# A change to a kernel

A Trainium2 kernel in raw Bass. Each change is traced through the code before it is run; then its result is given, and at the end why.

## The inputs

The reference program's inputs, by name, type and shape:

~~~text
x: float32 [32, 64, 1024]
cond_512: float32 [32, 128]
L0_cond_weights: float32 [4, 64, 64, 3]
L0_cond_biases: float32 [4, 64]
L0_cond_mod_w: float32 [4, 64, 128]
L0_cond_mod_b: float32 [4, 64]
L0_ffn_A: float32 [8, 16, 1024]
L0_ffn_B: float32 [8, 1024, 16]
L0_ffn_Wr: float32 [8, 1024]
L0_ffn_br: float32 [8]
L1_cond_weights: float32 [4, 64, 64, 3]
L1_cond_biases: float32 [4, 64]
L1_cond_mod_w: float32 [4, 64, 128]
L1_cond_mod_b: float32 [4, 64]
L1_ffn_gate: float32 [8, 16]
L1_ffn_kernel: float32 [1024, 1024]
L1_ffn_bias: float32 [1024]
L1_ffn_lora_A: float32 [16, 32, 1024]
L1_ffn_lora_B: float32 [16, 1024, 32]
L1_ffn_lora_A_shared: float32 [32, 1024]
L1_ffn_lora_B_shared: float32 [1024, 32]
L2_cond_weights: float32 [4, 64, 64, 3]
L2_cond_biases: float32 [4, 64]
L2_cond_mod_w: float32 [4, 64, 128]
L2_cond_mod_b: float32 [4, 64]
L2_ffn_base_W: float32 [1024, 1024]
L2_ffn_gate_W: float32 [28, 1024]
L2_ffn_lora_A: float32 [28, 8, 1024]
L2_ffn_lora_B: float32 [28, 1024, 8]
L3_cond_weights: float32 [4, 64, 64, 3]
L3_cond_biases: float32 [4, 64]
L3_cond_mod_w: float32 [4, 64, 128]
L3_cond_mod_b: float32 [4, 64]
L3_ffn_W: float32 [1024, 1024]
L3_ffn_b: float32 [1024]
L3_ffn_A: float32 [1024, 32]
L3_ffn_Bmat: float32 [32, 1024]
L3_ffn_LiMEs: float32 [8, 32]
~~~

## The kernel

This version passes the check below. Parts that the changes do not touch are left out, as marked.

~~~python
from contextlib import ExitStack
import concourse.bass as bass
from concourse import mybir
F32 = mybir.dt.float32
F32R = mybir.dt.float32r
U32 = mybir.dt.uint32
ACT = mybir.ActivationFunctionType
ALU = mybir.AluOpType
AX_X = mybir.AxisListType.X
RMAX = bass.bass_isa.ReduceOp.max
ds = bass.ds
LAYERS = 4
P = 128
B, C, L = 32, 64, 1024
# ... lines 15 to 22 left out
S0, G1, G2, G3, DS, CB, BT1, BT2, BT3, BX = range(10)
NMOD = 10
# ... lines 25 to 30 left out
ORDER = (14, 15) + tuple(range(14))
# ... lines 32 to 34 left out
def build(nc, a, out):
    ctx = ExitStack()
    with ctx:
# ... lines 38 to 124 left out
        mods = sb("mods", [P, NMOD, B])
        up_bias = sb("up_bias", [P, B, 12])
        mods_pair = sb("mods_pair", [P, 2, NMOD, 2])
# ... lines 128 to 178 left out
        names = """first_loaded prep_loaded style_loaded ident_ready conv_forms forms_T forms_out s_pe sq_ready d_pe
            var_ready std_ready bias_in bias_pe mods_ready pads_ready
            small_loaded narrow_pe wide_pe raw_act raw_dve shared_ready bias_row kernel_loaded kernel_act kernel_dve
            gate_loaded gate_ready mix_pe mix_act mix_stored mixed_loaded mixed_act mixed_dve base_act base_dve nat_ready
# ... lines 183 to 186 left out
            dve_mp dve_g dve_t dve_y dve_x dve_b dve_l dve_p dve_end dve_k dve_z dve_zt dve_o dve_e
# ... lines 188 to 202 left out
        def edge_count(l, g, step):
            return EDGE_OPS * (EDGE_SETS * l + g) + step
# ... lines 205 to 222 left out
        def load_cond_rest(eng, l):
            if l > 0:
                eng.wait_ge(s["dve_e"], edge_count(l, 0, 0))
# ... lines 226 to 241 left out
        def pool_load_edge(gp, l, g):
# ... lines 243 to 245 left out
            if not (l == 0 and g == 0):
                gp.wait_ge(s["dve_e"], edge_count(l, g - 1, 2))
# ... lines 248 to 260 left out
        def sp_shift_filter(sp, l, k, samples=(0, 1)):
# ... lines 262 to 272 left out
        def sp_step(sp, l, i, j, more, load_next):
# ... lines 274 to 279 left out
            if l == 0:
                sp_shift_filter(sp, l, n + 2, (1,))
                if load_next and j == 1:
                    load_kernel(sp, i + 2)
# ... lines 284 to 314 left out
        def act_filter_in(act, l, k, par):
# ... lines 316 to 318 left out
            for q in range(2):
                nc.scalar.activation(gu_hi[:, q], down_T[:], ACT.Copy,
                                     scale=mods_pair[:, par, G3, q:q + 1]).then_inc(s["act_g"], 1)
        def act_halves(act, l, k, par):
            act.wait_ge(s["pe_b"], pid(l, k) + 1)
            for q in range(2):
                nc.scalar.activation(fb_hi[:, q], halves_ps[:, q], ACT.Copy,
                                     scale=mods_pair[:, par, G2, q:q + 1]).then_inc(s["act_b"], 1)
        def act_split_x(act, l, k, par):
# ... lines 328 to 330 left out
            for q in range(2):
                nc.scalar.activation(x_hi[:, q, 1:M + 1], x_part(l, q), ACT.Copy,
                                     scale=mods_pair[:, par, S0, q:q + 1]).then_inc(s["act_x"], 1)
        def x_part(l, q):
            return x_in[:, q] if l > 0 else x_nat[:, q, 0:L - 1:2]
        def act_first(act, l, k, q, par):
            act.wait_ge(s["pe_p"], smp(l, k, q))
            nc.scalar.activation(xp_hi[:, q, 1:M + 1], ps[:, 3 + 2 * q, :], ACT.Identity,
                                 bias=mods_pair[:, par, BX, q:q + 1]).then_inc(s["act_p"], 1)
        def act_filter(act, l, k, par, samples=(0, 1)):
            act.wait_ge(s["pe_k"], pid(l, k) + 1)
            for q in samples:
                if not (l == 0 and is_zero(k)):
                    act.wait_ge(s["pe_y"], smp(l, k - 1, q))
                nc.scalar.activation(filt[q][:, :, 0, 0, :], filter_ps[:, q], ACT.Copy,
                                     scale=mods_pair[:, par, G1, q:q + 1]).then_inc(s["act_k"], 1)
        def act_y(act, l, k, q, par):
            act.wait_ge(s["pe_y"], smp(l, k, q))
            nc.scalar.activation(y_nat[q][:], ps[:, 6 + q, :], ACT.Identity, bias=mods_pair[:, par, CB, q:q + 1],
                                 scale=mods_pair[:, par, DS, q:q + 1]).then_inc(s["act_y"], 1)
# ... lines 351 to 476 left out
        def dve_prep_sq(dve, l):
# ... lines 478 to 482 left out
        def dve_prep_forms(dve, l):
# ... lines 484 to 496 left out
        def dve_prep_blurred(dve, l):
# ... lines 498 to 549 left out
        def dve_prep_lower(dve, l):
# ... lines 551 to 553 left out
            for w in range(2):
                last = v.tensor_tensor(first_lo[:, w, :], first_of[w], f(first_hi[:, w, :]), ALU.subtract)
            last.then_inc(s["forms_out"], 1)
        def dve_prep_s(dve, l):
            v = nc.vector
            dve.wait_ge(s["s_pe"], l + 1)
            for c in range(4):
                last = v.tensor_scalar(s_all[:, c], ps[:, 4, B * c:B * c + B], mod_b_col[:, c:c + 1], None, ALU.add)
            link(dve, last)
            v.tensor_tensor(s_sq[:], s_all[:], s_all[:], ALU.mult).then_inc(s["sq_ready"], 1)
        def dve_prep_var(dve, l):
            v = nc.vector
            dve.wait_ge(s["d_pe"], l + 1)
            v.tensor_scalar(var[:], ps[:, 4, 4 * B:8 * B].rearrange("p (c b) -> p c b", b=B), CONV_SCALE ** 2, DEMOD_EPS,
                            ALU.mult, ALU.add).then_inc(s["var_ready"], 1)
        def dve_prep_mods_s(dve, l):
            v = nc.vector
            v.tensor_copy(mods[:, S0], s_all[:, 0])
            v.tensor_scalar(mods[:, BT3], s_all[:, 3], bias_col[:, 2:3], None, ALU.mult)
            link(dve, v.tensor_scalar(mods[:, BT2], s_all[:, 2], bias_col[:, 1:2], 2.0, ALU.mult, ALU.mult))
            v.tensor_copy(bias_v[:, 1], mods[:, BT2]).then_inc(s["bias_in"], 1)
            link(dve, v.tensor_copy(up_bias[:], mods[:, BT2].unsqueeze(2).to_broadcast([P, B, 12])))
            v.tensor_scalar(up_bias[0:C, :, 0:1], up_bias[0:C, :, 0:1], 7.0 / 8.0, None, ALU.mult)
            link(dve, v.tensor_scalar(up_bias[C:P, :, 11:12], up_bias[C:P, :, 11:12], 7.0 / 8.0, None, ALU.mult))
        def dve_prep_mods(dve, l):
            v = nc.vector
            dve.wait_ge(s["std_ready"], l + 1)
            link(dve, v.reciprocal(d_all[:], std[:]))
            link(dve, v.tensor_tensor(newton[:], d_all[:], d_all[:], ALU.mult))
            link(dve, v.tensor_tensor(newton[:], newton[:], var[:], ALU.mult))
            link(dve, v.tensor_scalar(newton[:], newton[:], -0.5, 1.5, ALU.mult, ALU.add))
            link(dve, v.tensor_tensor(d_all[:], d_all[:], newton[:], ALU.mult))
            for m, x0, x1 in ((G1, d_all[:, 0], d_all[:, 1]), (G2, s_all[:, 1], s_all[:, 2]), (G3, d_all[:, 2], s_all[:, 3])):
                v.scalar_tensor_tensor(mods[:, m], x0, CONV_SCALE, x1, ALU.mult, ALU.mult)
            v.tensor_scalar(mods[:, DS], d_all[:, 3], CONV_SCALE, None, ALU.mult)
            v.tensor_scalar(mods[:, BT1], d_all[:, 1], bias_col[:, 0:1], None, ALU.mult)
            link(dve, v.tensor_tensor(newton[:, 0], var[:, 0], d_all[:, 0], ALU.mult))
            link(dve, v.tensor_scalar(mods[:, BX], newton[:, 0], bias_col[:, 0:1], 1.0 / CONV_SCALE, ALU.mult, ALU.mult))
        bias_cols = [ps[:, 4, (9 + n) * B:(10 + n) * B] for n in range(2)]
        def dve_prep_bias(dve, l):
            v = nc.vector
            dve.wait_ge(s["bias_pe"], 2 * l + 1)
            link(dve, v.tensor_tensor(bias_v[:, 0], bias_cols[0], mods[:, G3], ALU.mult))
            v.tensor_tensor(bias_v[:, 0], bias_v[:, 0], mods[:, BT3], ALU.add).then_inc(s["bias_in"], 1)
        def dve_prep_bias_out(dve, l):
            v = nc.vector
            dve.wait_ge(s["bias_pe"], 2 * l + 2)
            link(dve, v.tensor_tensor(mods[:, CB], bias_cols[1], mods[:, DS], ALU.mult))
            link(dve, v.tensor_scalar(mods[:, CB], mods[:, CB], bias_col[:, 3:4], None, ALU.add))
        def dve_prep_pads(dve, l):
            v = nc.vector
            for t, pad in ((e_x, 17), (e_h, 15), (e_z, 13), (e_z2, 11)):
# ... lines 606 to 613 stand in the diff
            nc.vector.tensor_copy(mods_pair[:, par], mods[:, :, ds(2 * k, 2)]).then_inc(s["dve_mp"], 1)
            dve.wait_ge(s["dve_mp"], pid(l, k) + 1)
        def dve_filter_in(dve, l, k, par):
            for q in range(2):
                dve.wait_ge(s["act_g"], smp(l, k, q))
                nc.vector.scalar_tensor_tensor(gu_lo[:, q], down_T[:], mods_pair[:, par, G3, q:q + 1], f(gu_hi[:, q]),
                                               ALU.mult, ALU.subtract).then_inc(s["dve_g"], 1)
        def dve_halves(dve, l, k, par):
            dve.wait_ge(s["act_b"], smp(l, k, 1))
            for q in range(2):
                nc.vector.scalar_tensor_tensor(fb_lo[:, q], halves_ps[:, q], mods_pair[:, par, G2, q:q + 1], f(fb_hi[:, q]),
                                               ALU.mult, ALU.subtract).then_inc(s["dve_b"], 1)
        def dve_split_x(dve, l, k, par, samples=(0, 1)):
            for q in samples:
                dve.wait_ge(s["act_x"], smp(l, k, q))
                nc.vector.scalar_tensor_tensor(x_lo[:, q, 1:M + 1], x_part(l, q), mods_pair[:, par, S0, q:q + 1],
                                               f(x_hi[:, q, 1:M + 1]), ALU.mult, ALU.subtract).then_inc(s["dve_x"], 1)
        def dve_first(dve, l, k, q, par):
            dve.wait_ge(s["act_p"], smp(l, k, q))
            nc.vector.scalar_tensor_tensor(xp_lo[:, q, 1:M + 1], ps[:, 3 + 2 * q, :], mods_pair[:, par, BX, q:q + 1],
                                           f(xp_hi[:, q, 1:M + 1]), ALU.add, ALU.subtract).then_inc(s["dve_l"], 1)
            dve.wait_ge(s["dve_l"], smp(l, k, q))
            b = ds(2 * k + q, 1)
            nc.vector.tensor_copy(xp_hi[0:C, q:q + 1, 1:M + 2:M], f(end_hi[:, b]))
            nc.vector.tensor_copy(xp_lo[0:C, q:q + 1, 1:M + 2:M], f(end_lo[:, b])).then_inc(s["dve_p"], 1)
        def dve_filter(dve, l, k, par, samples=(0, 1)):
            dve.wait_ge(s["act_k"], smp(l, k, samples[-1]))
            for q in samples:
                nc.vector.scalar_tensor_tensor(filt[q][:, :, 1, 0, :], filter_ps[:, q],
                                               mods_pair[:, par, G1, q:q + 1], f(filt[q][:, :, 0, 0, :]),
                                               ALU.mult, ALU.subtract).then_inc(s["dve_k"], 1)
        def dve_y(dve, l, g, k, q, par):
            dve.wait_ge(s["act_y"], smp(l, k, q))
            dve.wait_ge(s["dve_e"], edge_count(l, g, EDGE_OPS))
            ends = y_nat[q][:].rearrange("p (a b) -> p a b", b=2)[:, 0:M // 2:M // 2 - 1, :]
            nc.vector.tensor_copy(ends.unsqueeze(1), e_y[:, ds(2 * k + q, 1)]).then_inc(s["dve_y"], 1)
        def dve_edge(dve, l, g, stage_no):
            v = nc.vector
            b0, n = EDGE_GROUPS[g]
            def mod(m, rows, width):
                return mods[rows, m, b0:b0 + n].unsqueeze(2).to_broadcast([rows.stop - rows.start, n, width])
            def done(ins, step, wait=True):
                ins.then_inc(s["dve_e"], 1)
                if wait:
                    dve.wait_ge(s["dve_e"], edge_count(l, g, step))
            lo_r, all_r = slice(0, C), slice(0, P)
            if stage_no == 0:
                dve.wait_ge(s["e_loaded"], edge_loads(l, g))
                if not (l == 0 and g == 0):
                    dve.wait_ge(s["pe_e"], edge_stage(l, g, 0))
                m = mods[lo_r, S0, b0:b0 + n].unsqueeze(2).unsqueeze(3).to_broadcast([C, n, 2, 4])
                if l == 0:
# ... lines 666 to 710 left out
        def dve_step_0(dve, i, j, g_next, g_y):
# ... lines 712 to 714 left out
            if edges:
                dve_edge(dve, l, g_next, 0)
            dve_filter_in(dve, l, n + 2, j)
            dve_y(dve, l, g_y, n + 1, 0, 1 - j)
            if edges:
                dve_edge(dve, l, g_next, 1)
            dve_halves(dve, l, n + 2, j)
            if edges:
                dve_edge(dve, l, g_next, 2)
# ... lines 724 to 731 left out
            if edges:
                dve_edge(dve, l, g_next, 3)
            for q in range(2):
                dve_first(dve, l, n + 2, q, j)
            if edges:
                dve_edge(dve, l, g_next, 4)
            dve_add(dve, l, i, j)
        def dve_step(dve, l, i, j, more, one_more, g_next=None, g_y=None):
# ... lines 740 to 749 left out
            if edges:
                dve_edge(dve, l, g_next, 0)
# ... lines 752 to 756 left out
            if edges:
                dve_edge(dve, l, g_next, 1)
            if one_more:
                dve_y(dve, l, g_y, n + 1, 1, 1 - j)
            if more:
                dve_halves(dve, l, n + 2, j)
            if edges:
                dve_edge(dve, l, g_next, 2)
# ... lines 765 to 769 left out
            if more:
                dve_first(dve, l, n + 2, 0, j)
                if edges:
                    dve_edge(dve, l, g_next, 3)
                dve_first(dve, l, n + 2, 1, j)
                dve_filter(dve, l, n + 2, j)
            if edges:
                dve_edge(dve, l, g_next, 4)
# ... lines 778 to 781 left out
        def dve_drain_0(dve):
            l, m, i, n, g = 0, 1, GROUPS - 1, PAIRS - 2, EDGE_SETS - 1
            dve_prep_sq(dve, m)
            dve_prep_forms(dve, m)
            dve_y(dve, l, g, n + 1, 0, 1)
            dve_prep_blurred(dve, m)
            dve_y(dve, l, g, n + 1, 1, 1)
            dve_prep_s(dve, m)
            dve_route(dve, l, n)
            dve_prep_var(dve, m)
            dve_prep_mods_s(dve, m)
            dve_prep_mods(dve, m)
            dve_tail_in(dve, l, n)
            dve_prep_lower(dve, m)
            dve_prep_pads(dve, m)
            dve_mods_pair(dve, m, 0, 0)
            dve_edge(dve, m, 0, 0)
            dve_filter_in(dve, m, 0, 0)
            dve_route(dve, l, n + 1, 7)
            dve_prep_bias(dve, m)
            dve_edge(dve, m, 0, 1)
            dve_add(dve, l, i, 0)
            dve_tail_in(dve, l, n + 1)
            dve_prep_bias_out(dve, m)
            nc.vector.tensor_copy(mods_pair[:, 0, CB], mods[:, CB, 0:2])
            dve_split_x(dve, m, 0, 0)
            dve_halves(dve, m, 0, 0)
            dve_edge(dve, m, 0, 2)
            dve_mods_pair(dve, m, 1, 1)
            dve_filter_in(dve, m, 1, 1)
            dve_first(dve, m, 0, 0, 0)
            dve_add(dve, l, i, 1)
            dve_filter(dve, m, 0, 0)
            dve_edge(dve, m, 0, 3)
            dve_first(dve, m, 0, 1, 0)
            dve_edge(dve, m, 0, 4)
            dve_split_x(dve, m, 1, 1)
        def dve_drain(dve, l):
# ... lines 820 to 823 left out
            dve_prep_sq(dve, m)
            dve_y_lower(dve, l, n)
            dve_prep_forms(dve, m)
            dve_y(dve, l, g, n + 1, 0, 1)
            dve_prep_s(dve, m)
# ... lines 829 to 832 left out
            dve_prep_var(dve, m)
            dve_prep_blurred(dve, m)
            dve_prep_mods_s(dve, m)
            dve_prep_mods(dve, m)
            dve_tail_in(dve, l, n)
            dve_prep_lower(dve, m)
            dve_add(dve, l, i, 0)
            dve_prep_bias(dve, m)
            dve_y_lower(dve, l, n + 1)
            dve_prep_bias_out(dve, m)
            dve_prep_pads(dve, m)
            dve_mods_pair(dve, m, 0, 0)
            dve_edge(dve, m, 0, 0)
            dve_route(dve, l, n + 1)
            dve_filter_in(dve, m, 0, 0)
            dve_edge(dve, m, 0, 1)
            dve_split_x(dve, m, 0, 0)
            dve_halves(dve, m, 0, 0)
            dve_edge(dve, m, 0, 2)
            dve_first(dve, m, 0, 0, 0)
            dve_edge(dve, m, 0, 3)
            dve_first(dve, m, 0, 1, 0)
            dve_tail_in(dve, l, n + 1)
            dve_filter(dve, m, 0, 0)
            dve_edge(dve, m, 0, 4)
# ... lines 858 to 861 left out
        def dve_fill(dve, m):
            dve_halves(dve, m, 1, 1)
# ... lines 864 to 874 left out
            for q in range(2):
                dve_first(dve, m, 1, q, 1)
            if m == 3:
                dve_wide_3(dve)
        def mm3(out, st, mv, first, last, **kw):
            for t, (x0, x1) in enumerate(((0, 0), (1, 0), (0, 1))):
                ins = nc.tensor.matmul(out, st[x0], mv[x1], start=first and t == 0, stop=last and t == 2, **kw)
            return ins
        def pe_prep_modw(pe, l):
            tr = nc.tensor.transpose
            if l == 0:
                pe.wait_ge(s["ident_ready"], 2)
                pe.wait_ge(s["style_loaded"], 16)
            pe.wait_ge(*cond_loaded(l))
            pe.wait_ge(s["sq_forms"], l + 1)
            idc = ident[0:C, 0:C]
            for c in range(4):
                tr(ps[:, 2, C * c:C * c + C], mod_w_nat[:, c, :], idc)
                last = tr(ps[0:C, 2, C * (4 + c):C * (5 + c)], wsq_nat[:, c, :], idc)
            if l == 0:
                last = tr(ps[:, 4, 4 * C:4 * C + B], style_nat[:], ident[0:B, 0:B])
            last.then_inc(s["modw_T"], 1)
        def pe_prep_conv(pe, l):
            tr = nc.tensor.transpose
            pe.wait_ge(s["conv_forms"], l + 1)
            idc = ident[0:C, 0:C]
            for k in range(TAPS):
                tr(ps[0:C, 2, C * (3 + k):C * (4 + k)], tap(w_nat, 0, k)[0:C], idc)
                tr(ps[:, 2, C * k:C * k + C], down_nat[0:C, k].rearrange("p h c -> p (h c)"), idc)
                tr(ps[:, 3, P * k:P * k + P], mid_nat[:, k, :], ident[:])
            for w in range(2):
                tr(ps[:, 3 + 2 * w, 3 * P:4 * P], first_nat[:, 2 * w:2 * w + 2, :].rearrange("p h c -> p (h c)"), ident[:])
            for t in range(4):
                last = tr(ps[:, 5, C * t:C * t + C], up_nat[:, t].rearrange("p h c -> p (h c)"), ident[C:P, C:P])
            last.then_inc(s["forms_T"], 1)
        def pe_prep_s(pe, l):
            pe.wait_ge(s["modw_out"], l + 1)
            for c in range(4):
                last = nc.tensor.matmul(ps[:, 4, B * c:B * c + B], mod_w_T[:, c].rearrange("p h c -> p (h c)"), style_T[:],
                                        start=True, stop=True)
            last.then_inc(s["s_pe"], 1)
        def pe_prep_norms(pe, l):
            pe.wait_ge(s["sq_ready"], l + 1)
            for c in range(4):
                last = nc.tensor.matmul(ps[:, 4, B * (4 + c):B * (5 + c)], wsq_T[:, c].rearrange("p h c -> p (h c)"), s_sq[0:C, c],
                                        start=True, stop=True)
            last.then_inc(s["d_pe"], 1)
        def pe_prep_bias(pe, l, step):
            mm = nc.tensor.matmul
            pe.wait_ge(s["bias_in"], 2 * l + step + 1)
            pe.wait_ge(s["forms_hi"], l + 1)
            if step == 0:
                for k in range(TAPS):
                    last = mm(bias_cols[0], mid_T[:, k], bias_v[:, 1], start=k == 0, stop=k == 2)
            else:
                for h in range(2):
# ... lines 931 to 938 stand in the diff
            pe.wait_ge(s["dve_e"], edge_count(l, g, 2 * stage_no))
            if stage_no == 4:
                for h in range(2):
                    for k in range(TAPS):
                        rhs = e_z2[:, 0:n].rearrange("p b (e w) -> p b e w", e=2)[:, :, :, k + h:k + h + 3:2]
                        last = mm(ps[C * h:C * h + C, 7, 0:4 * n].rearrange("p (b e w) -> p b e w", b=n, e=2),
                                  down_T[:, k], rhs, start=k == 0, stop=k == 2)
            else:
                bank, rows, st, src, width = {
                    1: (2, P, [first_T[:, k].rearrange("p h c -> p (h c)") for k in range(3)], e_x, 7),
                    2: (4, P, [up_st[0:C, k].rearrange("p h c -> p (h c)") for k in range(3)], e_h, 6),
                    3: (7, P, [mid_T[:, k] for k in range(3)], e_z, 5)}[stage_no]
                for k in range(TAPS):
                    rhs = src[:, 0:n].rearrange("p b (e w) -> p b e w", e=2)[:, :, :, k:k + width]
                    last = mm(ps[0:rows, bank, 0:2 * n * width].rearrange("p (b e w) -> p b e w", b=n, e=2),
                              st[k], rhs, start=k == 0, stop=k == 2)
            last.then_inc(s["pe_e"], 1)
        halves_ps = ps[:, 2, :].rearrange("p (q t c) -> p q t c", q=2, c=C)
        filter_ps = ps[:, 4, :].rearrange("p (q t c) -> p q t c", q=2, c=C)
        def pe_halves(pe, l, k):
            pe.wait_ge(s["dve_g"], smp(l, k, 1))
            for t in range(2):
                last = mm3(halves_ps[:, :, t:t + TAPS, :], [m[:, t].rearrange("p h c -> p (h c)") for m in (mid_hi, mid_lo)],
                           [g[:] for g in (gu_hi, gu_lo)], t == 0, True, skip_group_check=True)
            last.then_inc(s["pe_b"], 1)
        def pe_first(pe, l, k, q):
            pe.wait_ge(s["dve_x"], smp(l, k, q))
            for w in range(2):
                last = mm3(ps[:, 3 + 2 * q, :], [t[:, w] for t in (first_hi, first_lo)],
                           [x[:, q, w:w + M] for x in (x_hi, x_lo)], w == 0, w == 1)
            last.then_inc(s["pe_p"], 1)
        def pe_filter(pe, l, k):
            pe.wait_ge(s["dve_b"], smp(l, k, 1))
            for n, (b0, u0) in enumerate(((1, 0), (0, 0), (1, 1), (0, 1), (1, 2))):
                last = mm3(filter_ps[:, :, u0:u0 + 2, :], [t[:, n:n + 2].rearrange("p t c -> p (t c)") for t in (up_hi, up_lo)],
                           [t[:, :, b0:b0 + 3:2, :] for t in (fb_hi, fb_lo)], n == 0, True, skip_group_check=True)
            last.then_inc(s["pe_k"], 1)
        def pe_conv(pe, l, k, q):
            pe.wait_ge(s["dve_p"], smp(l, k, q))
            pe.wait_ge(filt_shifted[q], 32 * (pid(l, k) + 1))
            for t in range(WIN):
                st = [filt[q][:, t, r].rearrange("p h c -> p (h c)") for r in range(2)]
                mv = [x[:, q, t:t + M] for x in (xp_hi, xp_lo)]
                last = mm3(ps[:, 6 + q, :], st, mv, t == 0, t == WIN - 1)
            last.then_inc(s["pe_y"], 1)
        def pe_transpose_y(pe, l, k, one_more, samples=(0, 1)):
            for q in samples:
                if one_more:
                    pe.wait_ge(s["dve_p"], smp(l, k + 1, q))
                pe.wait_ge(s["dve_y"], smp(l, k, q))
                for t in range(4):
                    last = nc.tensor.transpose(ps[:, 3 + 2 * q, P * t:P * t + P], y_nat[q][:, P * t:P * t + P], ident[:])
                last.then_inc(s["pe_t"], 1)
        def pe_step_0(pe, i, j, g_next):
# ... lines 993 to 996 left out
            if edges:
                pe_edge(pe, l, g_next, 1)
# ... lines 999 to 1003 left out
            if edges:
                pe.wait_ge(s["dve_e"], edge_count(l, g_next, 4))
                pe_halves(pe, l, n + 2)
                pe_edge(pe, l, g_next, 2)
                pe.wait_ge(s["dve_e"], edge_count(l, g_next, 6))
            pe.wait_ge(s["dve_k"], smp(l, n + 1, 1))
            pe_filter(pe, l, n + 2)
# ... lines 1011 to 1013 left out
            if edges:
                pe.wait_ge(s["act_y"], smp(l, n + 1, 1))
                pe_edge(pe, l, g_next, 3)
            pe_first(pe, l, n + 2, 0)
            pe_first(pe, l, n + 2, 1)
            if edges:
                pe_edge(pe, l, g_next, 4)
            pe_tail(pe, l, i, j)
            if edges:
                pe.wait_ge(s["dve_e"], edge_count(l, g_next, EDGE_OPS))
        def pe_step(pe, l, i, j, more, one_more, g_next=None, g_last=None):
# ... lines 1025 to 1035 left out
            if edges:
                pe_edge(pe, l, g_next, 1)
            if one_more:
                pe_conv(pe, l, n + 1, 1)
            if edges:
                pe.wait_ge(s["dve_e"], edge_count(l, g_next, 4))
            if more:
                pe_halves(pe, l, n + 2)
            if edges:
                pe_edge(pe, l, g_next, 2)
# ... lines 1046 to 1051 left out
            if more:
                pe_first(pe, l, n + 2, 0)
            if edges:
                pe_edge(pe, l, g_next, 3)
            if more:
                pe_first(pe, l, n + 2, 1)
            if edges:
                pe.wait_ge(s["dve_e"], edge_count(l, g_next, 6))
            if more:
                pe_filter(pe, l, n + 2)
            if edges:
                pe_edge(pe, l, g_next, 4)
            pe_project_T(pe, l, i, j)
            pe_ffn(pe, l, n, 1)
            if edges:
                pe.wait_ge(s["dve_e"], edge_count(l, g_next, EDGE_OPS))
            pe_tail(pe, l, i, j)
        def pe_enter(pe, m, between):
            pe.wait_ge(s["mods_ready"], m + 1)
            pe_edge(pe, m, 0, 1)
            pe.wait_ge(s["dve_e"], edge_count(m, 0, 4))
            pe_halves(pe, m, 0)
            pe_edge(pe, m, 0, 2)
            between()
            pe_first(pe, m, 0, 0)
            pe_edge(pe, m, 0, 3)
            pe_first(pe, m, 0, 1)
            pe.wait_ge(s["dve_e"], edge_count(m, 0, 6))
            pe_filter(pe, m, 0)
            pe_edge(pe, m, 0, 4)
        def pe_drain_0(pe):
# ... lines 1083 to 1085 left out
            pe_prep_modw(pe, m)
# ... lines 1087 to 1090 left out
            pe_prep_s(pe, m)
            pe_transpose_y(pe, l, n + 1, False)
            pe_prep_norms(pe, m)
            pe_project_T(pe, l, i, 0)
            pe.wait_ge(s["act_f"], whole_y(n + 1, 1))
            pe_prep_conv(pe, m)
            pe_project(pe, l, i, 1, 7)
            pe_tail(pe, l, i, 0)
            pe_prep_bias(pe, m, 0)
            pe.wait_ge(s["mods_ready"], m + 1)
            pe_edge(pe, m, 0, 1)
            pe_project_T(pe, l, i, 1)
            pe_prep_bias(pe, m, 1)
            pe.wait_ge(s["dve_e"], edge_count(m, 0, 4))
            pe_halves(pe, m, 0)
            pe.wait_ge(s["forms_out"], m + 1)
            pe_first(pe, m, 0, 0)
            pe_edge(pe, m, 0, 2)
            pe.wait_ge(s["dve_o"], pid(l, n + 1) + 1)
            pe_tail(pe, l, i, 1)
            pe.wait_ge(s["dve_e"], edge_count(m, 0, 6))
            pe_filter(pe, m, 0)
            pe_edge(pe, m, 0, 3)
            pe_first(pe, m, 0, 1)
            pe_edge(pe, m, 0, 4)
        def pe_drain(pe, l):
# ... lines 1117 to 1122 left out
            pe_prep_modw(pe, m)
            pe_conv(pe, l, n + 1, 1)
            pe_prep_s(pe, m)
# ... lines 1126 to 1128 left out
            pe_prep_norms(pe, m)
            pe.wait_ge(s["dve_o"], pid(l, n) + 1)
            pe_ffn(pe, l, n, 0)
            pe_prep_conv(pe, m)
# ... lines 1133 to 1137 left out
            pe_prep_bias(pe, m, 0)
            pe_prep_bias(pe, m, 1)
# ... lines 1140 to 1146 left out
        def pe_fill(pe, m):
# ... lines 1148 to 1153 left out
            pe.wait_ge(s["dve_e"], edge_count(m, 0, EDGE_OPS))
            pe_conv(pe, m, 0, 1)
            pe.wait_ge(s["dve_k"], smp(m, 0, 1))
            pe_filter(pe, m, 1)
# ... lines 1158 to 1161 left out
            pe_first(pe, m, 1, 0)
            pe_first(pe, m, 1, 1)
# ... lines 1164 to 1220 left out
        def load_kernel(sp, e):
            sp.wait_ge(s["kernel_dve"], 2 * e + 1)
            if is_zero(e):
                sp.wait_ge(s["forms_T"], 1)
            for h in range(2):
                sp.dma_start(kernel_in[:, h:KB:2], kernel_cols[h, e]).then_inc(s["kernel_loaded"], 16)
# ... lines 1227 to 1459 left out
        def mix_pe(pe, t):
            if t == 0:
                pe.wait_ge(s["gate_ready"], 1)
            pe.wait_ge(mix_loaded[t], 16)
            if t >= 2:
                pe.wait_ge(s["mix_act"], t - 1)
            for k in range(8):
                st = kb_cols(mix_in[0][:, L * t:L * t + L], k) if t < 4 else mix_in[1][:, P * (8 * (t - 4) + k):P * (8 * (t - 4) + k) + P]
                last = nc.tensor.matmul(ps[:, t % 2, 64 * k:64 * k + 64], st, gate_mat[:].rearrange("p c b -> p (c b)"),
                                        start=True, stop=True)
            last.then_inc(s["mix_pe"], 1)
        def mix_act(act, t):
            act.wait_ge(s["mix_pe"], t + 1)
            src = ps[:, t % 2, :].rearrange("p (k c b) -> p b k c", k=8, c=8)
            if t < 4:
                dst = mixed[0][:].rearrange("p b (k c r) -> p b k c r", k=KB, c=8)[:, :, :, :, t]
            else:
                dst = mixed[1][:].rearrange("p b (c s) -> p b s c", c=8)[:, :, 8 * (t - 4):8 * (t - 4) + 8, :]
            nc.scalar.activation(dst, src, ACT.Copy).then_inc(s["mix_act"], 1)
        def mix_store(sp):
            sp.wait_ge(s["mix_act"], 4)
            sp.dma_start(mixed_a_dram.rearrange("b p w -> p b w"), mixed[0][:]).then_inc(s["mix_stored"], 16)
            sp.wait_ge(s["mix_act"], 8)
# ... lines 1483 to 1521 left out
        def zc(l, n, step):
            return sum(PAIRS * x for x in Z_OPS[:l]) + Z_OPS[l] * n + step
# ... lines 1524 to 1542 left out
        def dve_route(dve, l, n, bank=0):
            v = nc.vector
            def done(ins, step):
                ins.then_inc(s["dve_z"], 1)
                dve.wait_ge(s["dve_z"], zc(l, n, step))
# ... lines 1548 to 1685 left out
        def dve_scan(dve, i, j, g_next, g_y):
# ... lines 1687 to 1689 left out
            if edges:
                dve_edge(dve, l, g_next, 0)
# ... lines 1692 to 1695 left out
            if edges:
                dve_edge(dve, l, g_next, 1)
            dve_scan_y(dve, n, 1, y_hi, y_lo)
            dve_halves(dve, l, n + 2, j)
            if edges:
                dve_edge(dve, l, g_next, 2)
            dve_first(dve, l, n + 2, 0, j)
# ... lines 1703 to 1707 left out
            if edges:
                dve_edge(dve, l, g_next, 3)
            dve_first(dve, l, n + 2, 1, j)
            if edges:
                dve_edge(dve, l, g_next, 4)
# ... lines 1713 to 1733 left out
        def pe_scan(pe, i, j, g_next, g_last):
# ... lines 1735 to 1739 left out
            if edges:
                pe_edge(pe, l, g_next, 1)
            else:
                pe_halves(pe, l, n + 2)
            pe_first(pe, l, n + 2, 0)
            pe_turn_w(pe, n + 2, j, raw[:, j, 0:M], j, 16 * (3 + i))
            pe_project_3(pe, n, y_hi, y_lo)
            if edges:
                pe.wait_ge(s["dve_e"], edge_count(l, g_next, 4))
                pe_halves(pe, l, n + 2)
                pe_edge(pe, l, g_next, 2)
                pe_conv(pe, l, n + 1, 1)
                pe.wait_ge(s["dve_e"], edge_count(l, g_next, 6))
            pe.wait_ge(s["dve_k"], smp(l, n + 1, 1))
            pe_filter(pe, l, n + 2)
            if g_last is not None:
                pe.wait_ge(s["dve_e"], edge_count(l, g_last, EDGE_OPS))
            if not edges:
                pe_conv(pe, l, n + 1, 1)
            pe_first(pe, l, n + 2, 1)
            if edges:
                pe.wait_ge(s["act_y"], smp(l, n + 1, 1))
                pe_edge(pe, l, g_next, 3)
                pe_edge(pe, l, g_next, 4)
# ... lines 1764 to 1961 left out
                            end = delta(p, b)
                        end.then_inc(s["fin_o"], 1)
                    mix(1)
                else:
                    last.then_inc(s["fin_f"], 1)
            for p in range(2, PAIRS):
                if p >= 4:
                    dense(p, 0)
                    if p == PAIRS - 1:
                        delta(p, 0).then_inc(s["fin_o"], 1)
                    dense(p, 1)
                pe.wait_ge(s["fin_z"], MIX_ORDER.index(ORDER[p] // 4) + 1)
                if p < PAIRS - 1:
                    delta(p, 0)
                delta(p, 1).then_inc(s["fin_o"], 1)
                if p in (2, 3):
                    mix(p)
        def final_sp(sp):
            def load_y(p):
                if p >= 4:
                    sp.wait_ge(s["fin_f"], p - 3)
                for r, t in enumerate(y_slot(p)):
                    sp.dma_start(f(t[:]).rearrange("p k c -> p (k c)"), y_dram[ORDER[p]][r]).then_inc(ring_loaded[p % 4], 16)
            def load_rest(p):
                if p >= 4:
                    sp.wait_ge(s["fin_x"], p - 3)
                sp.dma_start(res_ring[p % 4][:], xs_rows[ORDER[p]]).then_inc(rest_loaded[p % 4], 16)
            sp.wait_ge(s["pe_t"], smp(3, PAIRS - 1, 1))
            sp.wait_ge(s["spilled"], 32 * (SPILLED + 1))
            load_y(2)
            load_y(3)
            for p in range(4):
                load_rest(p)
            load_y(4)
            load_y(5)
            for p in range(PAIRS):
                sp.wait_ge(s["fin_x"], p + 1)
                sp.dma_start(out_rows[ORDER[p]], out_ring[p % 4][:]).then_inc(out_stored[p % 4], 16)
                if p + 4 < PAIRS:
                    load_rest(p + 4)
                if p + 6 < PAIRS:
                    load_y(p + 6)
            for t in range(4):
                sp.wait_ge(out_stored[t], 16 * 4)
        @block.sync
        def _(sp):
            load_cond_weights(sp, 0)
            load_cond_rest(sp, 0)
            sp_load_x(sp, 0, 0)
            load_adapters(sp)
            ffn_load(sp, 0)
# ... lines 2013 to 2021 stand in the diff
                    load_mixed_b(sp, 0)
                    load_kernel(sp, 1)
                if l + 1 < LAYERS:
                    ffn_load(sp, l + 1)
                if l == 3:
                    break
                with sp.Fori(0, GROUPS - 2) as i:
                    for j in range(2):
                        sp_step(sp, l, i, j, True, True)
                for j in range(2):
                    sp_step(sp, l, GROUPS - 2, j, True, j == 0)
                sp_drain(sp, l)
            for q in range(2):
                sp.wait_ge(stored[q], 16 * (GROUPS * 3 + 1))
            load_bmat(sp)
            with sp.Fori(0, GROUPS - 2) as i:
                for j in range(2):
                    sp_scan(sp, i, j, True, True)
            for j in range(2):
                sp_scan(sp, GROUPS - 2, j, j == 0, False)
            join_bias(sp)
            final_sp(sp)
        @block.gpsimd
        def _(gp):
            gp.memset(mid_nat[:], 0.0)
            gp.memset(ident[:], 0.0).then_inc(s["ident_ready"], 1)
            gp.wait_ge(s["ident_ready"], 1)
            gp.affine_select(out=ident[:], in_=ident[:], compare_op=ALU.not_equal, fill=1.0, base=0,
                             pattern=[[-1, P]], channel_multiplier=1).then_inc(s["ident_ready"], 1)
            for t in (up_hi, up_lo, end_hi, end_lo):
                gp.memset(f(t[:]), 0.0)
            for t in (xp_hi, xp_lo, filt[0], filt[1]):
                gp.memset(f(t[:]), 0.0)
            gp.memset(ones[:], 1.0)
            gp.memset(shared_b[:, :, 0:32], 0.0)
            gp.memset(z_sb[:], 0.0).then_inc(s["cleared"], 1)
            for l in range(LAYERS):
                pool_load_edge(gp, l, 0)
                if l + 1 < LAYERS:
                    load_cond_weights(gp, l + 1)
                for g in range(1, EDGE_SETS):
                    pool_load_edge(gp, l, g)
                if l + 1 < LAYERS:
                    load_cond_rest(gp, l + 1)
            load_limes(gp)
            final_pool(gp)
        @block.scalar
        def _(act):
            act.dma_start(style_nat[:], a["cond_512"]).then_inc(s["style_loaded"], 16)
            for q in range(2):
                act.sem_inc(stored[q], 16)
            act.sem_inc(s["spilled"], 32)
            load_gates(act)
            act_prep_modw(act, 0)
            act_root(act, 0)
            act_prep_conv(act, 0)
            act_filter_in(act, 0, 0, 0)
            act_split_x(act, 0, 0, 0)
# ... lines 2080 to 2093 stand in the diff
                act_y(act, 0, 0, q, 0)
            act_filter(act, 0, 1, 1)
            for q in range(2):
                act_first(act, 0, 1, q, 1)
            for half in range(2):
                split_kernel_act(act, 0, half)
            for l in range(LAYERS):
                if l > 0:
                    act_fill(act, l)
                with act.Fori(0, GROUPS - 1) as i:
                    for j in range(2):
                        if l == 3:
                            act_scan(act, i, j)
                        else:
                            act_step(act, l, i, j, True, True)
                if l + 1 < LAYERS:
                    act_drain(act, l)
            act_scan_out(act)
            final_act(act)
        @block.vector
# ... lines 2114 to 2119 stand in the diff
                    dve.wait_ge(s["cleared"], 1)
                part(dve, 0)
# ... lines 2122 to 2139 stand in the diff
            dve_narrow_0(dve)
            for q in range(2):
                dve_y(dve, 0, 0, 0, q, 0)
            dve_filter(dve, 0, 1, 1)
            for q in range(2):
                dve_first(dve, 0, 1, q, 1)
            for half in range(2):
                split_kernel_dve(dve, 0, half)
            for l in range(LAYERS):
                if l > 0:
                    dve_fill(dve, l)
                for i0, i1 in ((0, 3), (3, GROUPS - 1)):
                    for j in range(2):
                        dve_step(dve, l, i0, j, True, True, EDGE_STEPS[i0] if j == 0 else None, edge_set(2 * i0 + j + 1))
                    with dve.Fori(i0 + 1, i1) as i:
                        for j in range(2):
                            dve_step(dve, l, i, j, True, True, None, EDGE_STEPS[i0])
                if l + 1 < LAYERS:
                    dve_drain(dve, l)
            dve_scan_out(dve)
            final_dve(dve)
        @block.tensor
# ... lines 2162 to 2185 stand in the diff
            pe.wait_ge(s["dve_e"], edge_count(0, 0, EDGE_OPS))
            pe_narrow_0(pe)
            pe.wait_ge(s["dve_k"], smp(0, 0, 1))
            pe_filter(pe, 0, 1)
            pe.wait_ge(s["raw_dve"], part_count(0, 4))
            pe_conv(pe, 0, 0, 0)
            pe_conv(pe, 0, 0, 1)
            pe_first(pe, 0, 1, 0)
            pe_first(pe, 0, 1, 1)
            for l in range(LAYERS):
                if l > 0:
                    pe_fill(pe, l)
                for i0, i1 in ((0, 3), (3, GROUPS - 1)):
                    for j in range(2):
                        pe_step(pe, l, i0, j, True, True, EDGE_STEPS[i0] if j == 0 else None, EDGE_STEPS[i0] if j == 1 else None)
                    with pe.Fori(i0 + 1, i1) as i:
                        for j in range(2):
                            pe_step(pe, l, i, j, True, True)
                if l + 1 < LAYERS:
                    pe_drain(pe, l)
            final_pe(pe)
def kernel(**inputs):
    import numpy as np
    import concourse.bacc as bacc
    from concourse.bass_utils import run_bass_kernel_spmd
    nc = bacc.Bacc("TRN2", target_bir_lowering=False, num_devices=1)
    arrays, args = {}, {}
    for name in inputs:
        arr = np.ascontiguousarray(inputs[name])
        arrays["in_" + name] = arr
        args[name] = nc.dram_tensor("in_" + name, arr.shape, mybir.dt.from_np(arr.dtype), kind="ExternalInput").ap()
    out = nc.dram_tensor("out_x", (B, C, L), F32, kind="ExternalOutput").ap()
    build(nc, args, out)
    r = run_bass_kernel_spmd(nc, [arrays], core_ids=[0])
    return r.results[0]["out_x"]
~~~

## The check

Each version is built for the chip and then run in the instruction-level simulator with its race detector on. The run must end, and the outputs must be finite and agree with the reference within bounds. A version can fail by a data race, a semaphore race, a deadlock, NaN or inf, wrong values, a read of memory that it has not written, or a refusal by the build. The simulator fills memory that was never written with NaN and refuses most reads of bytes that still belong to an earlier tile.

## Change 1, to the kernel above

~~~diff
--- before.py
+++ after.py
@@ -606,8 +606,8 @@
                 v.memset(t[:, :, 0:pad + 1:pad], 0.0)
             v.memset(f(x_hi[:, :, 0:1]), 0.0)
             v.memset(f(x_lo[:, :, 0:1]), 0.0).then_inc(s["mods_ready"], 1)
-        DVE_PREP = (dve_prep_sq, dve_prep_forms, dve_prep_blurred, dve_prep_s, dve_prep_var, dve_prep_mods_s, dve_prep_mods,
-                    dve_prep_lower, dve_prep_bias, dve_prep_bias_out, dve_prep_pads)
+        DVE_PREP = (dve_prep_sq, dve_prep_forms, dve_prep_s, dve_prep_blurred, dve_prep_var, dve_prep_mods_s, dve_prep_mods,
+                    dve_prep_lower, dve_prep_pads)
         def dve_mods_pair(dve, l, k, par):
             if l > 0 or not isinstance(k, int):
                 dve.wait_ge(s["act_y"], smp(l, k - 2, 1))
@@ -931,8 +931,7 @@
                     for k in range(TAPS):
                         last = mm(bias_cols[1][C * h:C * h + C], down_T[:, k], bias_v[:, 0], start=k == 0, stop=k == 2)
             last.then_inc(s["bias_pe"], 1)
-        PE_PREP = (pe_prep_modw, pe_prep_s, pe_prep_norms, pe_prep_conv) + tuple(
-            lambda pe, l, step=step: pe_prep_bias(pe, l, step) for step in range(2))
+        PE_PREP = (pe_prep_modw, pe_prep_s, pe_prep_norms, pe_prep_conv)
         def pe_edge(pe, l, g, stage_no):
             mm = nc.tensor.matmul
             n = EDGE_GROUPS[g][1]
@@ -2013,9 +2012,9 @@
             sp_load_x(sp, 0, 1)
             sp_shift_filter(sp, 0, 0)
             sp_load_x(sp, 0, 2)
+            load_kernel(sp, 0)
             mix_store(sp)
             sp_shift_filter(sp, 0, 1)
-            load_kernel(sp, 0)
             for l in range(LAYERS):
                 if l == 0:
                     load_mixed_a(sp, 0)
@@ -2080,14 +2079,14 @@
             act_halves(act, 0, 0, 0)
             for q in range(2):
                 act_first(act, 0, 0, q, 0)
-                mix_act(act, 2 * q)
-                mix_act(act, 2 * q + 1)
             act_filter(act, 0, 0, 0)
-            mix_act(act, 4)
             act_filter_in(act, 0, 1, 1)
+            for t in range(3):
+                mix_act(act, t)
             act_split_x(act, 0, 1, 1)
+            mix_act(act, 3)
             act_halves(act, 0, 1, 1)
-            for t in (5, 6, 7):
+            for t in range(4, 8):
                 mix_act(act, t)
             act_narrow_0(act)
             for q in range(2):
@@ -2114,6 +2113,7 @@
         def _(dve):
             dve.sem_inc(s["dve_o"], 1)
             dve.sem_inc(s["kernel_dve"], 1)
+            nc.vector.memset(mods[:, CB], 0.0)
             dve.wait_ge(s["ident_ready"], 1)
             for part in DVE_PREP:
                 if part is dve_prep_lower:
@@ -2122,18 +2122,21 @@
             dve_mods_pair(dve, 0, 0, 0)
             dve_edge(dve, 0, 0, 0)
             dve_filter_in(dve, 0, 0, 0)
+            dve_prep_bias(dve, 0)
             dve_edge(dve, 0, 0, 1)
+            dve_prep_bias_out(dve, 0)
+            nc.vector.tensor_copy(mods_pair[:, 0, CB], mods[:, CB, 0:2])
             dve_split_x(dve, 0, 0, 0)
+            dve_halves(dve, 0, 0, 0)
+            dve_edge(dve, 0, 0, 2)
             gate_prep(dve)
-            dve_edge(dve, 0, 0, 2)
-            dve_halves(dve, 0, 0, 0)
-            dve_first(dve, 0, 0, 0, 0)
-            dve_edge(dve, 0, 0, 3)
-            dve_first(dve, 0, 0, 1, 0)
-            dve_edge(dve, 0, 0, 4)
+            for q in range(2):
+                dve_first(dve, 0, 0, q, 0)
             dve_filter(dve, 0, 0, 0)
             dve_mods_pair(dve, 0, 1, 1)
             dve_filter_in(dve, 0, 1, 1)
+            dve_edge(dve, 0, 0, 3)
+            dve_edge(dve, 0, 0, 4)
             dve_split_x(dve, 0, 1, 1)
             dve_halves(dve, 0, 1, 1)
             regroup_0(dve)
@@ -2162,24 +2165,26 @@
         def _(pe):
             for part in PE_PREP:
                 part(pe, 0)
+            pe_prep_bias(pe, 0, 0)
             pe.wait_ge(s["mods_ready"], 1)
             pe.wait_ge(s["forms_out"], 1)
             pe_edge(pe, 0, 0, 1)
+            pe_prep_bias(pe, 0, 1)
             pe.wait_ge(s["dve_e"], edge_count(0, 0, 4))
             pe_halves(pe, 0, 0)
+            pe_first(pe, 0, 0, 0)
             pe_edge(pe, 0, 0, 2)
-            pe_first(pe, 0, 0, 0)
+            pe_first(pe, 0, 0, 1)
+            pe.wait_ge(s["dve_e"], edge_count(0, 0, 6))
+            pe_filter(pe, 0, 0)
             mix_pe(pe, 0)
             pe_edge(pe, 0, 0, 3)
             mix_pe(pe, 1)
-            pe_first(pe, 0, 0, 1)
+            pe_edge(pe, 0, 0, 4)
             mix_pe(pe, 2)
-            pe_edge(pe, 0, 0, 4)
             mix_pe(pe, 3)
-            pe_filter(pe, 0, 0)
-            mix_pe(pe, 4)
             pe_halves(pe, 0, 1)
-            for t in (5, 6, 7):
+            for t in range(4, 8):
                 mix_pe(pe, t)
             pe.wait_ge(s["mix_act"], 8)
             pe.wait_ge(s["dve_p"], smp(0, 0, 1))
~~~

### Trace

1. Hunks in order.
 - `DVE_PREP`: `dve_prep_s` goes before `dve_prep_blurred`. Both bias parts leave. Touches bank 4, `bias_v`, `mods[:, CB]`, and when `mods_ready` fires.
 - `PE_PREP`: both `pe_prep_bias` steps leave (bank 4, columns 288 to 351, `bias_pe`).
 - Sync: `load_kernel(sp, 0)` goes ahead of `mix_store` (`kernel_in`, `kernel_loaded`).
 - Scalar: `mix_act` calls move behind `act_filter` and `act_filter_in(…,1,1)` (banks 0, 1, `mix_act`).
 - Vector, first hunk: memset of `mods[:, CB]`.
 - Vector, second hunk: bias parts sit around edge stage 1. A copy writes `mods_pair[:, 0, CB]`. Halves precede edge 2, `gate_prep` follows it, and edges 3 and 4 come after `dve_filter_in(0,1,1)`.
 - Tensor: bias 0 before edge 1, bias 1 after it, first 0 before edge 2, filter before `mix_pe(0)`, and the mixes are spread anew (banks 2, 3, 4, 5, 7, 0, 1).

2. Does the new prep order cycle? TensorE order is modw, s, norms, conv. `dve_prep_s` waits `s_pe`, 1, which `pe_prep_s` gives before conv. `dve_prep_blurred` then follows, ahead of any need of `pe_prep_conv` for `conv_forms`. `dve_prep_var` waits `d_pe`, and norms come before conv and need only `sq_ready`, given by `dve_prep_s`. The inner lines of blurred and of `act_prep_modw` are left out. On the printed waits there is no cycle.

3. Bias handshake with numbers. `bias_in` reaches 1 in `dve_prep_mods_s`. PE step 0 waits 1 and writes columns 288..319 of bank 4, so `bias_pe` is 1. VectorE's last printed read of bank 4 before that is in `dve_prep_var`, earlier in its strict FIFO than the copy that raises `bias_in`. `dve_prep_bias` waits `bias_pe` 1, reads the columns and raises `bias_in` to 2. PE step 1 waits 2 and writes columns 320..351, so VectorE's read of bank 4 is over. `dve_prep_bias_out` waits `bias_pe` 2. PE reaches step 1 after `pe_edge(…,1)`, whose wait is `edge_count(0,0,2)`, supplied by VectorE's stage 0 before `dve_prep_bias`. VectorE's stage 1 then needs `pe_e` from that same edge. No loop.

4. Is bank 4 rewritten under `dve_prep_bias_out`? PE's next bank 4 writer is edge 2. Its own wait, `edge_count(0, 0, 4)`, is met by VectorE's stage 1, which stands before `dve_prep_bias_out`; that alone would leave the read open to a PSUM collision. But `pe_first(pe, 0, 0, 0)` now stands between, and waits `dve_x` 1. `dve_split_x` comes after `dve_prep_bias_out`, whose first op is followed by a `link` wait. The read is therefore complete when edge 2 issues. `pe_halves`, ahead of it, writes only bank 2, and `pe_first` bank 3.

5. Who writes CB before it is read? `dve_mods_pair(0,0,0)` copies all ten rows of `mods`, and the new memset gives row CB finite zeros long before. Then the true CB is written with `link`, and `tensor_copy(mods_pair[:, 0, CB], …)` replaces the row. ScalarE may meanwhile read G3, S0 and G2 of the same tile: rows 3, 0, 2 against 5, disjoint bytes. The row's reader is `act_y`, which waits `pe_y`. `pe_conv` waits `dve_p` 1, raised later on VectorE than the copy. Pair 1 copies `mods` after bias_out. VectorE's edge 4 also comes later.

6. `mods_ready` now fires before the bias work. The printed waiter is PE before edge 1. Edge 1 reads `e_x` and `first_T`, and its pads are set by `dve_prep_pads`. `forms_out` is still waited for, covering the form reads of banks 2, 3 and 5.

7. Bank 2. Edge 1 wrote it; VectorE's stage 1 reads it and gives step 4; PE waits 4 before halves. ScalarE reads halves, then VectorE after `act_b` 2. The next writer, `pe_halves(0,1)`, waits `dve_g` 4, which comes from `dve_filter_in(0,1,1)`, behind `dve_halves(0,0,0)` in the FIFO. Ordered.

8. Filter in bank 4. The added `edge_count(0, 0, 6)` puts it after VectorE's stage 2 read of edge 2's sums. It also needs `dve_b` 2, given by `dve_halves`, now before stage 2. ScalarE's `act_filter` waits `pe_k` 1, and VectorE's filter waits `act_k` 2. PE filter for pair 1 waits `dve_k` 2. No two engines share the bank.

9. Do moved edges 3 and 4 starve `dve_first`? It reads `end_hi[:, b]` and `end_lo[:, b]`, with b 0 for sample 0 and 1 for sample 1. The writer's lines are left out, but the before version, `dve_drain` and `dve_drain_0` all run first 0 ahead of stage 3 with the whole edge group computed together, so the ends come from stages 0 to 2, finished here. Bank 7: PE edge 4 waits step 8, after VectorE's stage 3 read. Conv of sample 1 follows `EDGE_OPS`.

10. Cross-engine walk with mixes. ScalarE: halves, first 0, first 1 (`pe_p` 2), filter (`pe_k` 1). PE supplies all of these before `mix_pe(0)`. VectorE: halves, edge 2, `gate_prep`, firsts, filter, pair, `filter_in`. `mix_pe(0)` needs `gate_ready`, given after edge 2, which PE has already issued. PE edge 3 needs step 6, edge 4 step 8; VectorE stage 3 needs only PE edge 3. `mix_pe(2)` waits `mix_act` 1; ScalarE reaches it after `act_filter_in(0,1,1)`, whose scale is from `dve_mods_pair(0,1,1)`, itself right behind filter on VectorE. `mix_pe(3)` waits 2. `mix_act(3)` waits `mix_pe` 4, met before `pe_halves(0,1)`. `act_halves(0,1,1)` waits `pe_b` 2, and t = 4..7 alternate with waits 3..6. Last trip: `mix_pe(7)` waits 6, so bank 1's t = 5 is read. Then `mix_act` 8. No cycle.

11. Reuse by pair 1. `x_hi` is rewritten by `act_split_x(0,1,1)` after ScalarE waited `pe_p` 2 in `act_first`. `fb_hi` is rewritten after `pe_k` 1. `gate_prep`'s body is left out, so its scratch cannot be checked.

12. `load_kernel(sp, 0)` before `mix_store`. `kernel_dve` 1 is preset by `dve.sem_inc`, and the explicit `forms_T` 1 wait guards the forms' natives. It no longer follows `mix_act` 8. If `kernel_in` overlays `mix_in` or `mixed`, this is a race; the allocation is left out. `sp_shift_filter(sp, 0, 1)` remains after `mix_store`, and `mix_act` needs nothing from it.

13. Weighing. Nothing printed yields a fault. The riskiest access is edge 2's write of bank 4 against `dve_prep_bias_out`, closed by `pe.wait_ge(s["dve_x"], smp(l, k, q))` in `pe_first`. The remaining doubt is an unseen overlay of `kernel_in` or the scratch of `gate_prep`, either of which would show as a data race. The forecast is a pass.

Verdict before the run: it passes the check (chance of passing: 79 in 100).

### Result

The version passed the check.

## Why change 1 passed

A near version read memory that it had not written, or went out of bounds:

~~~text
RuntimeError: Attempt to read data for sbuf tensor mods (id: 81) accessed memory that's partially uninitialized
~~~

From that version to this one:

~~~diff
--- before.py
+++ after.py
@@ -2114,4 +2114,5 @@
             dve.sem_inc(s["dve_o"], 1)
             dve.sem_inc(s["kernel_dve"], 1)
+            nc.vector.memset(mods[:, CB], 0.0)
             dve.wait_ge(s["ident_ready"], 1)
             for part in DVE_PREP:
~~~

The weak place is row `CB` of `mods`. Before the change, `dve_prep_bias_out` was part of `DVE_PREP`, so its two writes of `mods[:, CB]` came ahead of `dve_mods_pair(dve, 0, 0, 0)`. Now it runs after edge stage 1. Yet `dve_mods_pair` still copies `mods[:, :, ds(2 * k, 2)]`, all ten rows, `CB` (row 5) included. No printed prep part that remains writes that row.

`nc.vector.memset(mods[:, CB], 0.0)` at the head of the vector block gives the row zeros first. The near version differs only by that line. Its message names `mods` as "partially uninitialized", which fits one unwritten row out of ten; that the reader was the copy in `dve_mods_pair` is likely, since the message names no instruction.

The placeholder then has to be replaced before use. `dve_prep_bias_out` writes the real `CB`, each op through `link`, and `nc.vector.tensor_copy(mods_pair[:, 0, CB], mods[:, CB, 0:2])` refreshes the row. Its printed reader for pair 0, `act_y`, waits `pe_y`, which follows `pe_conv`, which waits `dve_p`, raised by VectorE later. Pair 1 copies after `dve_prep_bias_out`. The deciding rule, that unwritten memory may as a rule not be read, comes from the check and its message.

The trace in hindsight. The forecast was right. Step 5 decided it: it saw that all ten rows are copied, that the memset supplies finite zeros, and that the true row arrives before `act_y`. Step 13 ranked the bank 4 write as riskier; the near run shows only the `CB` read, and the bank 4 ordering in step 4 stands on the printed waits. Step 9 rested on left-out edge bodies ("the ends come from stages 0 to 2") and on the order in other code. Steps 11 and 12 left `gate_prep` scratch and the placement of `kernel_in` open; the pass shows the simulator found no race there, and settles nothing about the chip. Step 2 also leaned on unseen prep lines.

To carry over. When the producer of one row of a shared tile is moved past a copy of the whole tile, check that the row holds written bytes at that copy, and that the true value reaches the copied tile before its first real reader.
